# A change to a kernel

A Trainium2 kernel in raw Bass. Each change is traced through the code before it is run; then its result is given, and at the end why.

## The inputs

The reference program's inputs, by name, type and shape:

~~~text
L0_attn_embeddings: float32 [8, 256, 128]
L0_attn_Wq: float32 [16, 128, 8]
L0_attn_bq: float32 [16, 8]
L0_attn_Wk: float32 [16, 128, 8]
L0_attn_bk: float32 [16, 8]
L0_attn_Wv: float32 [16, 128, 8]
L0_attn_bv: float32 [16, 8]
L0_attn_Wo: float32 [128, 128]
L0_attn_bo: float32 [128]
L0_ffn_Wr: float32 [8, 128]
L0_ffn_br: float32 [8]
L0_ffn_W1: float32 [8, 512, 128]
L0_ffn_b1: float32 [8, 512]
L0_ffn_W2: float32 [8, 128, 512]
L0_ffn_b2: float32 [8, 128]
L0_ffn_gamma: float32 [128]
L0_ffn_beta: float32 [128]
L1_attn_miu_x: float32 [1, 1, 128]
L1_attn_lambda_: float32 [5, 1, 1, 128]
L1_attn_A_lora: float32 [128, 160]
L1_attn_B_lora: float32 [5, 32, 128]
L1_attn_td_miu: float32 [1, 1, 128]
L1_attn_td_A: float32 [128, 64]
L1_attn_td_B: float32 [64, 128]
L1_attn_u: float32 [2, 64]
L1_attn_Wr: float32 [128, 128]
L1_attn_Wk: float32 [128, 128]
L1_attn_Wv: float32 [128, 128]
L1_attn_Wg: float32 [128, 128]
L1_attn_Wo: float32 [128, 128]
L1_attn_gn_gamma: float32 [128]
L1_attn_gn_beta: float32 [128]
L1_ffn_theta: float32 [128, 128]
L1_ffn_phi: float32 [128, 128]
L1_ffn_theta_noise: float32 [128, 128]
L1_ffn_phi_noise: float32 [128, 128]
L2_attn_ln_gamma: float32 [128]
L2_attn_ln_beta: float32 [128]
L2_attn_w_qkv: float32 [128, 384]
L2_attn_b_qkv: float32 [384]
L2_attn_w_out: float32 [128, 128]
L2_attn_b_out: float32 [128]
L2_ffn_Wqkv: float32 [6, 128, 3072]
L2_ffn_q_scale: float32 [6, 64]
L2_ffn_k_scale: float32 [6, 64]
L2_ffn_Wo: float32 [6, 1024, 128]
L2_ffn_ln_g: float32 [6, 128]
L2_ffn_ln_b: float32 [6, 128]
L2_ffn_W1: float32 [6, 128, 682]
L2_ffn_b1: float32 [6, 682]
L2_ffn_W2: float32 [6, 341, 128]
L2_ffn_b2: float32 [6, 128]
L3_attn_Wqkv: float32 [128, 384]
L3_attn_Wout: float32 [128, 128]
L3_attn_bout: float32 [128]
L3_ffn_gate_kernel: float32 [128, 8]
L3_ffn_w0_kernel: float32 [8, 128, 256]
L3_ffn_w1_kernel: float32 [8, 128, 256]
L3_ffn_wo_kernel: float32 [8, 256, 128]
~~~

## The kernel

This version passes the check below. Parts that the changes do not touch are left out, as marked.

~~~python
from contextlib import ExitStack
import numpy as np
import concourse.bass as bass
from concourse import mybir
ALU = mybir.AluOpType
ACT = mybir.ActivationFunctionType
AX = mybir.AxisListType
F32 = mybir.dt.float32
BF16 = mybir.dt.bfloat16
U32 = mybir.dt.uint32
P = 128
D = 128
B, SEQ = 8, 256
TILES = B * SEQ // P
HALVES = SEQ // P
HEADS, DK = 16, 8
# ... lines 17 to 19 left out
class Signals:
    def __init__(self, nc, ctx, stage, seeded=False, **per):
        names = list(per) + ["apart"] * ("apart" not in per)
        self.sems = {name: ctx.enter_context(nc.semaphore(stage + "_" + name)) for name in names}
        self.per = per
        self.base = {name: int(seeded) for name in per}
    def __getitem__(self, name):
        return self.sems[name]
    def __call__(self, name, step, k=0):
        return self.sems[name], step * self.per[name] + (self.base[name] + k)
    def use(self, per):
        assert set(per) <= set(self.sems)
        self.per = per
# ... lines 33 to 40 left out
    def ended(self, steps, names=None):
        for name in names or self.per:
            self.base[name] += self.per[name] * steps
class Chain:
    def __init__(self, eng, signals, name, step):
        self.eng, self.signals, self.name, self.step, self.n = eng, signals, name, step, 0
# ... lines 47 to 54 left out
    def done(self):
        assert self.n == self.signals.per[self.name], (self.name, self.n)
# ... lines 57 to 66 left out
NORM_SIGNALS = dict(norm_chain=1, moments=1, var=1, rstd=1, xn=1, xT_psum=1, xT=1)
class Norm:
    def __init__(self, chip, ctx, tiles, turned=True):
        self.tiles = tiles
        sb = lambda name, shape: ctx.enter_context(chip.nc.sbuf_tensor(chip.tag + "norm_" + name, shape, F32))
# ... lines 72 to 80 left out
def norm_vector(nc, dve, sig, m, step, source, target, used, which="", settled=()):
    T = m.tiles
# ... lines 83 to 100 left out
def norm_rstd(nc, pool, sig, chip, m, step, which=""):
    pool.wait_ge(*sig("var" + which, step, 1))
    nc.gpsimd.tensor_tensor(m.rstd[:, :], m.var[:, :], chip.minus_half[:, :].to_broadcast([P, m.tiles]), ALU.pow)\
# ... lines 104 to 119 left out
TWO_PI_2 = float(np.float32(np.round((TWO_PI - TWO_PI_1) * 2 ** 20) / 2 ** 20))
# ... lines 121 to 126 left out
        sb = lambda name, shape: ctx.enter_context(nc.sbuf_tensor("angle_" + name, shape, F32))
        parts, angle, turns = sb("parts", [P, 4, D]), sb("sum", [P, 2, D]), sb("turns", [P, 2, D])
        sig = chip.once
        sig.use(dict(loaded=64, chain=10, reduced=1, set=2, entered=16 * (L1_GROUPS + 1)))
# ... lines 131 to 170 left out
def stage_l1_ffn(chip, cossin):
    nc, sig = chip.nc, chip.loop
    sig.use(L1_FFN_SIGNALS)
    T = TILES // L1_GROUPS
    with ExitStack() as ctx:
        sb = lambda name, shape: ctx.enter_context(nc.sbuf_tensor(chip.tag + name, shape, F32))
# ... lines 177 to 246 left out
        def _(pool):
            for step in range(L1_GROUPS):
                pool.wait_ge(*sig("var", step, 1))
                nc.gpsimd.tensor_tensor(norm.rstd[:, of(step)], norm.var[:, of(step)], chip.minus_half[:, :].to_broadcast([P, T]), ALU.pow)\
# ... lines 251 to 274 left out
EXPERTS = 8
TOKEN_TILES = 4
LOADS = 4
def moe_signals(gated, chunks):
    per = dict(NORM_SIGNALS, logits=1, routed=1, top=1, gap=1, exp_gap=1, h_psum=EXPERTS * chunks,
               hidden=EXPERTS * chunks, o_psum=EXPERTS, mixed=EXPERTS, x=1 if gated else 2, route_chain=10)
    if gated:
        per.update(silu=EXPERTS * chunks)
    else:
        per.update(rwT_psum=1, rwT=1, bias_psum=1, based=1, moments2=1, var2=1, rstd2=1, out_chain=3)
    return per
def stage_moe(chip, level):
    nc, T = chip.nc, TOKEN_TILES
    sig, loaded = chip.loop, chip.once
# ... lines 289 to 296 left out
    with ExitStack() as ctx:
        sb = lambda name, shape, dt=F32: ctx.enter_context(nc.sbuf_tensor(chip.tag + name, shape, dt))
        ps = lambda name, shape: ctx.enter_context(nc.psum_tensor(chip.tag + name, shape, F32))
# ... lines 300 to 306 left out
        if not gated:
            b_gate, b_up, b_down = sb("b_gate", [P, EXPERTS]), sb("b_up", [P, EXPERTS, chunks]), sb("b_down", [EXPERTS, D])
            gamma, beta = sb("gamma", [P, D]), sb("beta", [P, D])
# ... lines 310 to 330 left out
        def _(sp):
            names = [("w_gate", w_gate), ("iota", iota)]
            if not gated:
                names += [("b_gate", b_gate), ("b_up", b_up), ("b_down", b_down), ("gamma", gamma), ("beta", beta)]
# ... lines 335 to 458 left out
        def _(pool):
            def deviation(step):
                pool.wait_ge(*sig("var", step, 1))
                nc.gpsimd.tensor_tensor(norm.rstd[:, of(step)], norm.var[:, of(step)], chip.minus_half[:, :].to_broadcast([P, T]), ALU.pow)\
                  .then_inc(sig["rstd"], 1)
            def second_deviation(step):
                pool.wait_ge(*sig("var2", step, 1))
                nc.gpsimd.tensor_tensor(rstd2[:, :], var2[:, :], chip.minus_half[:, :].to_broadcast([P, T]), ALU.pow)\
# ... lines 467 to 473 left out
        def _(dve):
            def statistics(step):
                first = of(step).start
                for t in range(T):
                    ins = nc.vector.bn_stats(norm.stats[:, first + t, :], x_of(step)[:, t, :])
                ins.then_inc(sig["norm_chain"], 1)
                sig.apart(dve, "norm_chain", step, 1)
                for t in range(T):
                    ins = nc.vector.bn_aggr(norm.moments[:, first + t, :], norm.stats[:, first + t, :])
# ... lines 483 to 485 left out
            def normalize(step):
# ... lines 487 to 491 left out
                first = of(step).start
                for t in range(T):
                    ins = nc.vector.tensor_scalar(xn[:, step % 2, t, :], x_of(step)[:, t, :], norm.moments[:, first + t, 0:1],
                                                  norm.rstd[:, first + t:first + t + 1], ALU.subtract, ALU.mult)
                ins.then_inc(sig["xn"], 1)
            def choose(step):
# ... lines 498 to 501 left out
                else:
                    ins = nc.vector.tensor_tensor(logits[:, :, :], lg, b_gate[:, :].rearrange("p (a e) -> p a e", a=1).to_broadcast([P, T, EXPERTS]), ALU.add)
# ... lines 504 to 514 left out
            def route(step, chain):
# ... lines 516 to 523 left out
                ids = iota[:, :].rearrange("p (a e) -> p a e", a=1).to_broadcast(every)
                chain(nc.vector.tensor_tensor(to, ids, indexf[:, :, 0:1].to_broadcast(every), ALU.is_equal))
                chain(nc.vector.tensor_tensor(pick[:, :, :], ids, indexf[:, :, 1:2].to_broadcast(every), ALU.is_equal))
                chain(nc.vector.tensor_tensor(to, to, weights[:, :, 0:1].to_broadcast(every), ALU.mult))
                chain(nc.vector.tensor_tensor(pick[:, :, :], pick[:, :, :], weights[:, :, 1:2].to_broadcast(every), ALU.mult))
# ... lines 529 to 569 left out
            def finish_mix(step, out):
# ... lines 571 to 575 left out
                out(nc.vector.tensor_tensor(mix, mix, gamma[:, :].rearrange("p (a d) -> p a d", a=1).to_broadcast(row), ALU.mult))
                nc.vector.tensor_tensor(mix, mix, beta[:, :].rearrange("p (a d) -> p a d", a=1).to_broadcast(row), ALU.add).then_inc(sig["x"], 1)
# ... lines 578 to 631 left out
def joined(a, prefix, parts):
    columns = []
    for name, width in parts:
        v = a.pop(prefix + name) if prefix + name in a else a[name]
        v = np.asarray(v, np.float32).reshape(v.shape[0], width)
        columns.append(np.concatenate([v, np.zeros((P - v.shape[0], width), np.float32)]))
    return np.concatenate(columns, axis=1)
GROUPS, BAND = 4, 32
PAIRS = HEADS // 2
ROOM = 3
# ... lines 642 to 653 stand in the diff
        per.update(heads=2, negmax=GROUPS, negmaxT=1, q_aug=2)
    if level == 2:
        per.update(norm_chain_a=1, moments_a=1, var_a=1, rstd_a=1, xn_a=1, residual=1)
    return per
def stage_attention(chip, level):
    nc, sig, once = chip.nc, chip.loop, chip.once
    causal, softmax = level != 2, level != 3
    cut = causal and softmax
    scale = float(DK) ** -0.5
    dram = chip.dram
    T = HALVES
# ... lines 665 to 670 stand in the diff
        pack = sb("pack", [P, sum(width for _, width in ATTN_PARTS[level])])
# ... lines 672 to 679 stand in the diff
        if level == 2:
            chip.tag, tag = chip.tag + "second_", chip.tag
            second_norm = Norm(chip, ctx, 2 * T, turned=False)
            chip.tag = tag
            x1 = sb("x1", [P, T, D])
        xn, xT = sb("xn", [P, T, D]), sb("xT", [P, SEQ])
        if softmax:
            q_heads, k_heads, q_aug = (sb(name, [P, ROOM, GROUPS, SEQ]) for name in ("q_heads", "k_heads", "q_aug"))
        else:
            flat, k_heads, turned = sb("flat", [P, ROOM, 4, SEQ]), sb("k_heads", [P, ROOM, 2, GROUPS, SEQ]), sb("turned", [P, 2, 2, SEQ])
        v = sb("v", [P, ROOM, T, HEADS, BAND])
# ... lines 691 to 696 stand in the diff
        duo = ps("duo", [P, 2, T * SEQ])
        pvT = ps("pvT", [P, 2, SEQ])
        turn = ps("turn", [P, 4 * P])
        tokens2 = lambda bank: bank[:, 0:SEQ].rearrange("p (t d) -> p t d", t=T)
        kinds2 = lambda bank: bank.rearrange("p (n s) -> p n s", n=2)
        runs = lambda step: 0 <= step < B
# ... lines 703 to 706 left out
        def _(sp):
            sp.dma_start(pack[:, :], dram[f"A{level}_pack"]).then_inc(once["loaded"], 16)
            sp.dma_start(masks[:, :], dram["masks"]).then_inc(once["loaded"], 16)
        @block.tensor
        def _(pe):
            def turn_free(*before):
                for name, step, count in before:
                    if runs(step) and name in sig.per:
                        pe.wait_ge(*sig(name, step, count))
                        return
            def duo_free(*before):
                for name, step, count in before:
                    if runs(step) and name in sig.per:
# ... lines 720 to 726 left out
            def project(step):
# ... lines 728 to 730 left out
                for n, w in enumerate([wq, wk] if softmax else [wq, wk, tiles["wq_swap"], tiles["wk_swap"]]):
                    ins = nc.tensor.matmul(duo[:, n // 2, (n % 2) * SEQ:(n % 2 + 1) * SEQ], w[:, :], xT[:, :], start=True, stop=True)
# ... lines 733 to 740 left out
            def first_score(step, g):
# ... lines 742 to 746 left out
                if cut:
                    for j in range(GROUPS):
                        nc.tensor.matmul(kinds2(quad[:, j, :])[:, :, 0:P], ident_bf[:, :],
                                         mask[:, :].rearrange("p (o s) -> p o s", o=1).to_broadcast([P, T, P]),
                                         start=True, stop=False, skip_group_check=True)
                for t in range(T):
                    for j in range(GROUPS):
                        band = slice(BAND * j, BAND * (j + 1))
                        if softmax:
                            query, key = q_heads[band, step % ROOM, g, :], k_heads[band, step % ROOM, g, :]
                        else:
                            query, key = flat[band, step % ROOM, 0, :], k_heads[band, step % ROOM, 0, g, :]
                        if cut:
                            ins = nc.tensor.matmul(quad[:, j, t * P:(2 * t + 1) * P], query[:, t * P:(t + 1) * P],
                                                   key[:, 0:(t + 1) * P], start=False, stop=True, skip_group_check=True)
                        else:
                            ins = nc.tensor.matmul(quad[:, j, t * SEQ:(t + 1) * SEQ], query[:, t * P:(t + 1) * P], key,
                                                   start=True, stop=True, skip_group_check=True)
# ... lines 765 to 769 left out
                for t in range(T):
                    ins = nc.tensor.transpose(turn[:, t * P:(t + 1) * P], negmax[:, t, :], chip.ident[:, :])
                ins.then_inc(sig["negmaxT"], 1)
            def score(step, n):
                if softmax and n % 4 == 0:
                    pe.wait_ge(*sig("q_aug", step, n // 4 + 1))
# ... lines 776 to 786 stand in the diff
                        if softmax:
                            query, key = q_aug[band, step % ROOM, g, :], k_heads[band, step % ROOM, g, :]
                        else:
# ... lines 790 to 796 stand in the diff
                    pe.wait_ge(*once("set", 1))
                if g == 0:
                    pe.wait_ge(*sig("v", step, 1))
# ... lines 800 to 806 stand in the diff
                        ins = nc.tensor.matmul(pvT[BAND * j:BAND * (j + 1), g % 2, first:SEQ], v[:, step % ROOM, t, GROUPS * g + j, :],
                                               probs[:, GROUPS * g + j, t * SEQ:(t + 1) * SEQ - first], start=t == 0, stop=t == T - 1,
                                               skip_group_check=True)
                ins.then_inc(sig["pvT"], 1)
            def turn_weighed(step, half):
                pe.wait_ge(*sig("ctxr", step, half + 1))
# ... lines 813 to 828 left out
            def body(s):
# ... lines 830 to 834 left out
                if runs(s - 1):
                    duo_free(("probs", s - 1, 1))
# ... lines 837 to 842 left out
                if runs(s - 1):
                    duo_free(("probs", s - 1, 2))
# ... lines 845 to 848 left out
                if runs(s - 1):
                    duo_free(("probs", s - 1, 3))
                    score(s - 1, 3)
                if runs(s + 1):
                    duo_free(("probs", s - 1, 4), ("probs", s - 1, 3), ("probs", s - 1, 2), ("probs", s - 1, 1), ("probs", s - 2, 8), ("probs", s - 2, 7), ("probs", s - 2, 6), ("probs", s - 2, 5), ("rope", s, 1), ("heads", s, 2), ("probs", s - 2, 4), ("probs", s - 2, 3), ("probs", s - 2, 2), ("probs", s - 2, 1), ("probs", s - 3, 8), ("probs", s - 3, 7), ("probs", s - 3, 6), ("probs", s - 3, 5))
# ... lines 854 to 864 left out
                if runs(s - 1):
                    duo_free(("rope", s + 1, 1), ("heads", s + 1, 2), ("probs", s - 1, 4))
# ... lines 867 to 869 left out
                if runs(s - 1):
                    duo_free(("probs", s - 1, 5))
# ... lines 872 to 877 left out
                if runs(s - 1):
                    duo_free(("probs", s - 1, 6))
# ... lines 880 to 885 left out
                if runs(s - 1):
                    duo_free(("probs", s - 1, 7))
# ... lines 888 to 890 left out
                if runs(s):
                    duo_free(("probs", s - 1, 8), ("probs", s - 1, 7), ("probs", s - 1, 6), ("probs", s - 1, 5), ("rope", s + 1, 1), ("heads", s + 1, 2))
# ... lines 893 to 896 left out
        def _(act):
            def copy_xT(step):
# ... lines 899 to 903 left out
                if level == 2:
                    ins = nc.scalar.activation(xT[:, :], turn[:, 0:SEQ], ACT.Identity, bias=tiles["beta"][:, 0:1],
                                               scale=tiles["gamma"][:, 0:1])
# ... lines 907 to 909 left out
            def read_projection(step, half):
# ... lines 911 to 914 left out
                if softmax:
                    for g in (2 * half, 2 * half + 1):
                        for n, (to, bias) in enumerate(((q_heads, tiles["bq"]), (k_heads, tiles["bk"]))):
                            ins = nc.scalar.activation(to[:, step % ROOM, g, :], duo[:, 0, n * SEQ:(n + 1) * SEQ], ACT.Identity,
                                                       bias=bias[:, g:g + 1], scale=heads_of[:, g:g + 1])
                    ins.then_inc(sig["heads"], 1)
                else:
                    nc.scalar.activation(flat[:, step % ROOM, 0:2, :], kinds2(duo[:, 0, :]), ACT.Copy).then_inc(sig["flat"], 1)
# ... lines 923 to 928 left out
            def exponential(step, n):
# ... lines 930 to 932 left out
                to = probs[:, 2 * n:2 * n + 2, :]
                nc.scalar.activation(to, duo[:, :, 0:T * SEQ - (P if causal else 0)], ACT.Exp, scale=scale).then_inc(sig["probs"], 1)
# ... lines 935 to 983 left out
        def _(pool):
            def power(m, step, which):
                pool.wait_ge(*sig("var" + which, step, 1))
                nc.gpsimd.tensor_tensor(m.rstd[:, of(step)], m.var[:, of(step)], chip.minus_half[:, :].to_broadcast([P, T]), ALU.pow)\
# ... lines 988 to 992 left out
            def add_bias(step):
# ... lines 994 to 1000 left out
                nc.gpsimd.tensor_tensor(xs, xs, bo[:, :].rearrange("p (a d) -> p a d", a=1).to_broadcast([P, T, D]), ALU.add)\
                  .then_inc(sig["based"], 1)
            def only_heads(step, kind):
                pool.wait_ge(*(sig("rope", step, 1) if kind else sig("flat", step, 1)))
                if step >= ROOM:
                    pool.wait_ge(*(sig("scores", step - ROOM + 1) if kind else sig("first_scores", step - ROOM + 1)))
                keys = flat[:, step % ROOM, 2 * kind + 1:2 * kind + 2, :].to_broadcast([P, GROUPS, SEQ])
                of_group = heads_of[:, :].rearrange("p (g o) -> p g o", o=1).to_broadcast([P, GROUPS, SEQ])
# ... lines 1009 to 1029 left out
        def _(dve):
            def statistics(m, source, step, which):
                if step > 1:
                    dve.wait_ge(*sig("rstd" + which, step - 1))
                first = of(step).start
                for t in range(T):
                    ins = nc.vector.bn_stats(m.stats[:, first + t, :], source[:, t, :])
                ins.then_inc(sig["norm_chain" + which], 1)
                sig.apart(dve, "norm_chain" + which, step, 1)
                for t in range(T):
                    ins = nc.vector.bn_aggr(m.moments[:, first + t, :], m.stats[:, first + t, :])
# ... lines 1041 to 1043 left out
            def normalize(m, source, target, step, which):
                dve.wait_ge(*sig("rstd" + which, step, 1))
                first = of(step).start
                for t in range(T):
                    ins = nc.vector.tensor_scalar(target[:, t, :], source[:, t, :], m.moments[:, first + t, 0:1],
                                                  m.rstd[:, first + t:first + t + 1], ALU.subtract, ALU.mult)
# ... lines 1050 to 1065 left out
            def copy_v(step):
# ... lines 1067 to 1070 left out
                if step >= ROOM:
                    dve.wait_ge(*sig("pvT", step - ROOM + 1))
                vh = turn[:, 0:SEQ].rearrange("p (t h c) -> p t h c", t=T, c=DK)
                if softmax:
                    bias = tiles["bv"][:, :].rearrange("p (o h c) -> p o h c", o=1, c=DK).to_broadcast([P, T, HEADS, DK])
                    ins = nc.vector.tensor_tensor(v[:, step % ROOM, :, :, 0:DK], vh, bias, ALU.add)
# ... lines 1077 to 1082 stand in the diff
                cos, sin = (tiles["rope"][:, n:n + 1, :].to_broadcast([P, 2, SEQ]) for n in range(2))
                dve.wait_ge(*sig("proj", step, 1))
                dve.wait_ge(*sig("rope", step))
                nc.vector.tensor_tensor(turned[:, 1], kinds2(duo[:, 1, :]), sin, ALU.mult).then_inc(sig["rope_chain"], 1)
                dve.wait_ge(*sig("flat", step, 1))
                nc.vector.tensor_tensor(turned[:, 0], kinds2(duo[:, 0, :]), cos, ALU.mult).then_inc(sig["rope_chain"], 1)
                dve.wait_ge(*sig("rope_chain", step, 2))
                nc.vector.tensor_tensor(flat[:, step % ROOM, 2:4, :], turned[:, 0], turned[:, 1], ALU.add).then_inc(sig["rope"], 1)
            def reduce(step, g):
                if softmax:
# ... lines 1093 to 1097 left out
                    if causal:
# ... lines 1099 to 1119 left out
            def divide(step, half):
# ... lines 1121 to 1131 left out
                for t in range(T):
                    ins = nc.vector.tensor_tensor(context[:, t, 2 * half:2 * half + 2, :, :], weighed[:, 2 * t:2 * t + 2, :, 0:DK],
                                                  to[:, 2 * t:2 * t + 2].to_broadcast([P, 2, GROUPS, DK]), ALU.mult)
                ins.then_inc(sig["context"], 1)
            def add_output(step):
                dve.wait_ge(*sig("out_psum", step, 1))
                dve.wait_ge(*sig("based", step, 1))
                xs = x_of(step)
                nc.vector.tensor_tensor(xs, tokens2(turn), xs, ALU.add).then_inc(sig["x"], 1)
            def body(s):
                if runs(s + 3):
# ... lines 1143 to 1148 stand in the diff
                    add_output(s - 3)
                if softmax and runs(s - 1):
# ... lines 1151 to 1174 stand in the diff
    sig.ended(B)
    once.ended(1)
RW_HEADS, HS = 2, 64
LORA_R, TD_R = 32, 64
MIXES = 5
LANES = P // LORA_R
KEYS = 32
INNER_LEVELS, OUTER_LEVELS = 6, 3
# ... lines 1183 to 1189 left out
RW_PARTS = [("miu_x", 1), ("lambda", MIXES), ("td_miu", 1), ("u", 1), ("gamma", 1), ("beta", 1), ("A", MIXES * LORA_R),
            ("B4", LANES * D), ("B5", D), ("td_A", TD_R), ("td_B", D), ("wr", D), ("wk", D), ("wv", D), ("wg", D), ("wo", D),
            ("level_masks", INNER_LEVELS * KEYS)]
def stage_rwkv(chip):
    nc, dram, sig, once = chip.nc, chip.dram, chip.loop, chip.once
    sig.use(RW_SIGNALS)
    once.use(dict(loaded=16, set=1))
    T = HALVES
    with ExitStack() as ctx:
        sb = lambda name, shape, dt=F32: ctx.enter_context(nc.sbuf_tensor(chip.tag + name, shape, dt))
        ps = lambda name, shape: ctx.enter_context(nc.psum_tensor(chip.tag + name, shape, F32))
        pack = sb("pack", [P, sum(width for _, width in RW_PARTS)])
        tiles = views(pack, RW_PARTS)
# ... lines 1203 to 1221 left out
        runs = lambda step: 0 <= step < B
# ... lines 1223 to 1231 left out
        def _(pe):
# ... lines 1233 to 1255 left out
            def project_lora(step):
# ... lines 1257 to 1260 left out
                for f in range(MIXES):
                    at = f % LANES * LORA_R
                    ins = nc.tensor.matmul(turn[at:at + LORA_R, f // LANES, :], tiles["A"][:, f * LORA_R:(f + 1) * LORA_R], xm[:, :],
                                           start=True, stop=True, skip_group_check=True)
# ... lines 1265 to 1292 left out
            def level(step, n):
# ... lines 1294 to 1304 left out
                for b in range(SEQ // KEYS if n < INNER_LEVELS else SEQ // (2 * half)):
                    first = KEYS * b if n < INNER_LEVELS else 2 * half * b
                    other = first if n < INNER_LEVELS else first + half
                    row, t = first % P, first // P
                    for h in range(RW_HEADS):
# ... lines 1310 to 1316 left out
                        ins = nc.tensor.matmul(to, keys[head(h), first:first + half], queries[head(h), other:other + half],
                                               start=True, stop=True, skip_group_check=True)
                ins.then_inc(sig["levels" if n < INNER_LEVELS else "outer_levels"], 1)
            def weigh(step):
# ... lines 1321 to 1327 left out
                for h in range(RW_HEADS):
                    by, vh = weights[:, step % 2, h, :, :], v[:, step % MORE, :, head(h)]
                    to = [y[:, t * P + HS * h:t * P + HS * (h + 1)] for t in range(T)]
                    nc.tensor.matmul(to[0], by[:, 0, :], vh[:, 0, :], start=True, stop=True, skip_group_check=True)
                    nc.tensor.matmul(to[1], by[:, 2, :], vh[:, 0, :], start=True, stop=False, skip_group_check=True)
                    ins = nc.tensor.matmul(to[1], by[:, 1, :], vh[:, 1, :], start=False, stop=True, skip_group_check=True)
# ... lines 1334 to 1399 left out
        def _(act):
# ... lines 1401 to 1465 left out
            def scale_y(step):
                act.wait_ge(*sig("ynT_psum", step, 1))
                act.wait_ge(*sig("gated", step))
                nc.scalar.activation(ynT[:, :], turn[:, 0, :], ACT.Identity, bias=tiles["beta"][:, 0:1],
                                     scale=tiles["gamma"][:, 0:1]).then_inc(sig["ynT"], 1)
# ... lines 1471 to 1494 left out
        def _(pool):
            def deviation(step):
# ... lines 1497 to 1499 left out
                nc.gpsimd.tensor_tensor(norm.rstd[:, of(step)], norm.var[:, of(step)], chip.minus_half[:, :].to_broadcast([P, T]), ALU.pow)\
                  .then_inc(sig["rstd"], 1)
            def add_xT(step):
# ... lines 1503 to 1505 left out
                nc.gpsimd.tensor_tensor(mixd[:, step % 2, :, :], mixd[:, step % 2, :, :],
                                        xT[:, step % MORE:step % MORE + 1, :].to_broadcast([P, MIXES, SEQ]), ALU.add).then_inc(sig["mixed"], 1)
# ... lines 1508 to 1514 left out
            def update_k(step, n):
# ... lines 1516 to 1523 left out
                nc.gpsimd.tensor_tensor(mine, mine, other.to_broadcast([P, SEQ >> n, 1 << (n - 1)]), ALU.mult)\
                  .then_inc(sig["k_update" if n < INNER_LEVELS else "k_outer"], 1)
            def y_deviation(step):
# ... lines 1527 to 1529 left out
                nc.gpsimd.tensor_tensor(y_rstd[:, step % 2, :], y_var[:, step % 2, :],
                                        chip.minus_half[:, :].to_broadcast([P, T * RW_HEADS]), ALU.pow).then_inc(sig["y_rstd"], 1)
# ... lines 1532 to 1558 left out
        def _(dve):
            def statistics(step):
# ... lines 1561 to 1563 left out
                first = of(step).start
                for t in range(T):
                    ins = nc.vector.bn_stats(norm.stats[:, first + t, :], x_of(step)[:, t, :])
                ins.then_inc(sig["norm_chain"], 1)
                sig.apart(dve, "norm_chain", step, 1)
                for t in range(T):
                    ins = nc.vector.bn_aggr(norm.moments[:, first + t, :], norm.stats[:, first + t, :])
# ... lines 1571 to 1573 left out
            def normalize(step):
# ... lines 1575 to 1577 left out
                first = of(step).start
                for t in range(T):
                    ins = nc.vector.tensor_scalar(xn[:, step % 2, t, :], x_of(step)[:, t, :], norm.moments[:, first + t, 0:1],
                                                  norm.rstd[:, first + t:first + t + 1], ALU.subtract, ALU.mult)
# ... lines 1582 to 1618 left out
            def update_r(step, n):
# ... lines 1620 to 1627 left out
                nc.vector.tensor_tensor(mine, mine, other.to_broadcast([P, SEQ >> n, 1 << (n - 1)]), ALU.mult)\
                  .then_inc(sig["r_update" if n < INNER_LEVELS else "r_outer"], 1)
            def mask(step):
# ... lines 1631 to 1633 left out
                by = tiles["level_masks"][:, :].rearrange("p (o x) -> p o x", o=1).to_broadcast([P, T, width])
# ... lines 1635 to 1676 left out
            def body(s):
                if runs(s - 3):
                    mask(s - 3)
# ... lines 1680 to 1725 left out
REACH = QBLOCK + WINDOW
# ... lines 1727 to 1739 left out
STACK_SIGNALS = dict(xsT=1, proj=CHUNKS + HALVES, square=CHUNKS, norm2=CHUNKS, half_turns=CHUNKS,
                     turn_sum=CHUNKS, clamped=CHUNKS, rnorm=CHUNKS, qk=CHUNKS, qkT_psum=2 * CHUNKS, qkT=2 * CHUNKS,
                     v=HALVES, vwin0=16 * VPIECES, vwin1=16 * VPIECES, scores=QUADS, negmax=QUADS, shifted=QUADS, probs=QUADS,
# ... lines 1743 to 1746 left out
def stage_stack(chip):
    nc, dram, att, layer_sig, once = chip.nc, chip.dram, chip.loop, chip.layer, chip.once
    once.use(dict(set=4, loaded=64, tables=DEPTH))
    with ExitStack() as ctx:
        sb = lambda name, shape, dt=F32: ctx.enter_context(nc.sbuf_tensor(chip.tag + name, shape, dt))
        ps = lambda name, shape: ctx.enter_context(nc.psum_tensor(chip.tag + name, shape, F32))
# ... lines 1753 to 1758 left out
        ident_bf, band = sb("ident_bf", [P, P], BF16), sb("band", [P, 2 * HALVES, REACH], BF16)
# ... lines 1760 to 1767 left out
        shifted, probs = sb("shifted", [P, 2, 2, 2 * HALVES, REACH]), sb("probs", [P, 2, 2, 2 * HALVES, REACH])
# ... lines 1769 to 1790 left out
        runs = lambda step: not isinstance(step, int) or 0 <= step < STEPS
# ... lines 1792 to 1801 left out
        with nc.Block() as block:
            @block.gpsimd
            def _(pool):
                nc.gpsimd.memset(z[:, :, 0:1], 0.0).then_inc(once["set"], 1)
                nc.gpsimd.memset(zc[:, 0:1], 0.0).then_inc(once["set"], 1)
                for b in range(B):
                    pool.wait_ge(*att("var", b, 1))
                    nc.gpsimd.tensor_tensor(m.rstd[:, of_entry(b)], m.var[:, of_entry(b)], chip.minus_half[:, :].to_broadcast([P, HALVES]), ALU.pow)\
# ... lines 1810 to 1864 left out
            def _(sp):
                sp.dma_start(base[:, :, :, :], dram["T_base"]).then_inc(once["loaded"], 16)
                sp.dma_start(rows[:, :, :, :, :], dram["T_rows"]).then_inc(once["loaded"], 16)
                sp.dma_start(ident_bf[:, :], dram["ident_bf"]).then_inc(once["loaded"], 16)
# ... lines 1869 to 1879 left out
        def _(sp):
# ... lines 1881 to 1901 left out
            with sp.Fori(0, DEPTH - 1) as layer:
                first = layer * B
# ... lines 1904 to 1910 left out
                load(layer + 1, "wo", "wo", *att("out_psum", first + 7, 1))
                both(first + 8)
                for name in ("w1", "w2", "cols"):
                    load(layer + 1, name, "ffn", *att("z", first + 7 + B, 2))
# ... lines 1915 to 1919 left out
        def _(pe):
# ... lines 1921 to 1948 left out
            def score(step, m):
# ... lines 1950 to 1954 left out
                for h in range(2):
                    nc.tensor.matmul(score_psum[:, h, 0:2 * HALVES * REACH], ident_bf[:, :],
                                     band[:, :, :].rearrange("p t k -> p (t k)"), start=True, stop=False,
                                     skip_group_check=True)
                for i in range(2):
                    for t in range(HALVES):
                        for c in range(2):
                            for h in range(2):
# ... lines 1963 to 1967 left out
                                ins = nc.tensor.matmul(score_psum[c * QBLOCK:(c + 1) * QBLOCK, h, at:end],
                                                       qkT[of_head, 0, 2 * m + i, block * QBLOCK:(block + 1) * QBLOCK],
                                                       qkT[of_head, 1, 2 * m + i, first_key:(block + 1) * QBLOCK],
                                                       start=False, stop=i == 1 and t == HALVES - 1, skip_group_check=True)
                ins.then_inc(att["scores"], 1)
            def turn_probs(step, n):
                pe.wait_ge(*att("probs", step, n // 2 + 1))
                pe.wait_ge(*att("probsT", step, n))
                for h in range(2):
                    for t in range(HALVES):
                        ins = nc.tensor.transpose(flip[0:REACH, (2 * h + t) * P:(2 * h + t + 1) * P],
                                                  probs[:, (n // 2) % 2, h, (n % 2) * HALVES + t, :], chip.ident[:, :])
                ins.then_inc(att["probsT_psum"], 1)
            def weigh(step, n):
# ... lines 1982 to 1985 left out
                for h in range(2):
                    for t in range(HALVES):
                        for c in range(2):
                            block = slice(c * QBLOCK, (c + 1) * QBLOCK)
                            ins = nc.tensor.matmul(pv[block, h, t, :], probsT[:, n % 2, h, t, block],
                                                   v_win[:, 2 * t + c, 2 * n + h, :], start=True, stop=True,
                                                   skip_group_check=True)
# ... lines 1993 to 2154 left out
        def _(act):
# ... lines 2156 to 2180 left out
            def exponential(step, m):
# ... lines 2182 to 2184 left out
                nc.scalar.activation(probs[:, m % 2], shifted[:, m % 2], ACT.Exp).then_inc(att["probs"], 1)
# ... lines 2186 to 2293 left out
        def _(pool):
# ... lines 2295 to 2300 left out
            def power(step, n):
# ... lines 2302 to 2308 left out
                nc.gpsimd.tensor_tensor(rnorm[:, n, :], clamped[:, n, :], chip.minus_half[:, :].to_broadcast([P, LH]), ALU.pow)\
                  .then_inc(att["rnorm"], 1)
            def scale(step, n):
# ... lines 2312 to 2314 left out
                nc.gpsimd.tensor_tensor(heads, heads, rnorm[:, n, :].rearrange("p (h o) -> p h o", o=1).to_broadcast([P, LH, LD]),
                                        ALU.mult).then_inc(att["qk"], 1)
            def deviation(step):
                pool.wait_ge(*att("var", step, 1))
                nc.gpsimd.tensor_tensor(rstd[:, :], var[:, :], chip.minus_half[:, :].to_broadcast([P, HALVES]), ALU.pow)\
# ... lines 2320 to 2355 left out
        def _(dve):
            def rotate(step, n):
# ... lines 2358 to 2370 left out
                nc.vector.tensor_tensor(out[:, 0], heads, cos.to_broadcast([P, LH, LD]), ALU.mult)
                for half in range(2):
                    to, source = (slice(0, LD // 2), slice(LD // 2, LD))[::1 if half == 0 else -1]
                    ins = nc.vector.tensor_tensor(out[:, 1, :, to], heads[:, :, source], sin[:, :, to].to_broadcast([P, LH, LD // 2]),
# ... lines 2375 to 2382 left out
            def shift(step, m):
# ... lines 2384 to 2388 left out
                if m > 1 or follows(step):
                    dve.wait_ge(*att("probs", step, m - 1))
                nc.vector.tensor_tensor(shifted[:, m % 2], scores, negmax[:, m % 2].to_broadcast([P, 2, 2 * HALVES, REACH]), ALU.add)\
                  .then_inc(att["shifted"], 1)
            def divide(step, n):
# ... lines 2394 to 2400 left out
                nc.vector.tensor_tensor(to, pv[:, :, :, 0:LD], rsum[:, n % 2].to_broadcast([P, 2, HALVES, LD]), ALU.mult)\
# ... lines 2402 to 2525 left out
        for number, (level, part) in enumerate(stages):
# ... lines 2527 to 2545 left out
def kernel(**inputs):
# ... lines 2547 to 2550 left out
    for name, a in layout(inputs).items():
        a = np.ascontiguousarray(a)
# ... lines 2553 to 2558 left out
def layout(inputs):
    w = {name: np.asarray(a) for name, a in inputs.items()}
    a = {"x": w["L0_attn_embeddings"], "ident": np.eye(P, dtype=np.float32)}
# ... lines 2562 to 2564 left out
    a["iota"] = rows(np.arange(EXPERTS, dtype=np.float32))
# ... lines 2566 to 2574 left out
    a["L3_w_down"] = split(w["L3_ffn_wo_kernel"])
    attention_layout(w, a, rows)
    rwkv_layout(w, a)
    stack_layout(w, a)
    return a
def attention_layout(w, a, rows):
# ... lines 2581 to 2587 stand in the diff
    a["heads_of"] = (row // DK == group).astype(np.float32)
    a["aug_of"] = (row == DK * ((group + 1) % GROUPS)).astype(np.float32)
    def of_heads(v, elsewhere=0.0):
        return np.where(a["heads_of"] > 0, mixed(v.reshape(1, D)).T, elsewhere).astype(np.float32)
    heads = lambda v: v.transpose(1, 0, 2).reshape(D, D)
# ... lines 2593 to 2603 left out
    q3, k3, v3 = (w["L3_attn_Wqkv"][:, n * D:(n + 1) * D] for n in range(3))
    a["A3_wq"], a["A3_wk"], a["A3_wv"] = mixed(q3), mixed(k3), v3
    a["A3_wq_swap"], a["A3_wk_swap"] = mixed(q3[:, pairs]), mixed(k3[:, pairs])
    a["A3_wo"], a["A3_bo"] = w["L3_attn_Wout"], rows(w["L3_attn_bout"])
    theta = np.power(np.float32(10000.0), (-2.0 * (np.arange(DK // 2, dtype=np.float32) - 1.0) / DK).astype(np.float32))
    angle = (np.arange(SEQ, dtype=np.float32)[:, None] * theta.astype(np.float32)[None, :]).astype(np.float64)
# ... lines 2610 to 2618 stand in the diff
    a["RW_miu_x"], a["RW_td_miu"], a["RW_u"] = (column(w["L1_attn_" + n]) for n in ("miu_x", "td_miu", "u"))
    a["RW_gamma"], a["RW_beta"] = column(w["L1_attn_gn_gamma"]), column(w["L1_attn_gn_beta"])
    a["RW_lambda"] = w["L1_attn_lambda_"].reshape(MIXES, D).T
    a["RW_A"] = w["L1_attn_A_lora"]
    lanes = np.zeros((LANES, LORA_R, LANES, D), np.float32)
    lanes[np.arange(LANES), :, np.arange(LANES), :] = w["L1_attn_B_lora"][:LANES]
# ... lines 2625 to 2628 left out
    key, query = np.arange(P)[:, None, None] % KEYS, np.arange(KEYS)[None, None, :]
    size = 1 << np.arange(INNER_LEVELS)[None, :, None]
    within = (key // size == query // size) & (key % size < size // 2) & (query % size >= size // 2)
    a["RW_level_masks"] = np.where(size == 1, key == query, within).astype(np.float32).reshape(P, INNER_LEVELS * KEYS)
    a["RW_pack"] = joined(a, "RW_", RW_PARTS)
def stack_layout(w, a):
# ... lines 2635 to 2640 left out
    w2 = np.zeros((depth, FF_CHUNKS * P, D), np.float32)
    w2[:, :FF] = t["W2"]
    a["T_w2"] = w2.reshape(depth, FF_CHUNKS, P, D).transpose(0, 2, 1, 3)
    b1 = np.zeros((depth, 2, FF_CHUNKS * P), np.float32)
    b1[:, :, :FF] = t["b1"].reshape(depth, 2, FF)
    b1 = b1.reshape(depth, 2 * FF_CHUNKS, P).transpose(0, 2, 1)
    a["T_cols"] = np.concatenate([b1] + [t[n][:, :, None] for n in ("ln_g", "ln_b", "b2")], axis=2)
    swap = lambda v: np.roll(v, LD // 2, axis=-1)
    scales = np.stack([t["q_scale"], swap(t["q_scale"]), t["k_scale"], swap(t["k_scale"])], axis=1)
    a["T_rows"] = np.broadcast_to(scales[None, :, :, None, :], (P, depth, 4, 1, LD))
    half = np.arange(0, LD, 2, dtype=np.float32)
    inv_freq = (1.0 / np.power(np.float32(10000.0), half / LD)).astype(np.float32)
    n = np.arange(SEQ, dtype=np.float32)
    freqs = (n[:, None] * inv_freq[None, :]).astype(np.float64)
    factor = ((half + 0.4 * LD) / (1.4 * LD)).astype(np.float64)[None, :] ** ((n - SEQ // 2) / (WINDOW // 2))[:, None]
    cos, sin, factor = (np.concatenate([v, v], axis=1) for v in (np.cos(freqs), np.sin(freqs), factor))
    sin = sin * np.where(np.arange(LD) < LD // 2, -1.0, 1.0)
    base = np.stack([8 * cos * factor, 8 * sin * factor, cos / factor, sin / factor])
    a["T_base"] = base.astype(np.float32).reshape(4, HALVES, P, LD).transpose(2, 0, 1, 3)
# ... lines 2660 to 2662 left out
    blocks = [np.where(seen & (key + QBLOCK * n >= 0), 0.0, MASKED) for n in range(BLOCKS)]
    band = np.stack([np.concatenate(blocks[2 * t:2 * t + 2], axis=0) for t in range(HALVES)], axis=1)
    a["T_band"] = np.tile(band, (1, 2, 1)).astype(mybir.dt.np(BF16))
~~~

## The check

Each version is built for the chip and then run in the instruction-level simulator with its race detector on. The run must end, and the outputs must be finite and agree with the reference within bounds. A version can fail by a data race, a semaphore race, a deadlock, NaN or inf, wrong values, a read of memory that it has not written, or a refusal by the build. The simulator fills memory that was never written with NaN and refuses most reads of bytes that still belong to an earlier tile. The race detector takes semaphore waits and drains, with what follows from them, as order. Queue order serves between TensorE's matmuls and transposes, except in the row-tile case below; on another engine it does not order a compute instruction's write after an earlier compute instruction's read, whatever the distance. It also counts as data races, when nothing orders them, two engines on one PSUM bank and 32-partition quadrant, reads included; two matmuls from different row tiles of one tiling mode into one bank and quadrant; and two Pool instructions in which different Q7 cores both read or both write the same 16 partitions, the cores being counted from each operand's start partition. A wait on an engine's compute instruction covers its earlier compute instructions. Most reads of SBUF or PSUM bytes last written under another tensor's name are refused, padding included.

## Change 1, to the kernel above

~~~diff
--- before.py
+++ after.py
@@ -642,12 +642,14 @@
 _every = [("wq", D), ("wk", D), ("wv", D), ("heads_of", GROUPS)]
 _softmax = [("bq", GROUPS), ("bk", GROUPS), ("aug_of", GROUPS), ("bv", D)]
 _last = [("bo", D), ("wo", D)]
-ATTN_PARTS = {0: _every + _softmax + _last, 2: [("gamma", 1), ("beta", 1)] + _every + _softmax + _last,
-              3: _every + [("wq_swap", D), ("wk_swap", D), ("rope", 2 * SEQ)] + _last}
+ATTN_PARTS = {0: _every + _softmax + [("limits", P)] + _last, 2: [("gamma", 1), ("beta", 1)] + _every + _softmax + _last,
+              3: _every + [("wq_swap", D), ("wk_swap", D), ("rope", 2 * SEQ), ("limits", P)] + _last}
 def attention_signals(level):
     per = dict(norm_chain=1, moments=1, var=1, rstd=1, xn=1, based=1, xT_psum=1, xT=1, proj=1, v_psum=1, v=1,
                first_scores=GROUPS, scores=PAIRS, probs=PAIRS, pvT=GROUPS, ctxr=2, ctx_psum=2, ctx_chain=2,
                context=2, ctxT_psum=1, ctxT=1, out_psum=1, x=1)
+    if level != 2:
+        per.update(kept=PAIRS)
     if level == 3:
         per.update(flat=1, rope=1, rope_chain=2, k_heads=2, den_probs=GROUPS, den=GROUPS)
     else:
@@ -665,6 +667,7 @@
     sig.use(attention_signals(level))
     once.use(dict(loaded=32, set=3 if softmax else 1))
     drained = "negmax" if softmax else "den_probs"
+    usable = "kept" if causal else "probs"
     with ExitStack() as ctx:
         sb = lambda name, shape, dt=F32: ctx.enter_context(nc.sbuf_tensor(chip.tag + name, shape, dt))
         ps = lambda name, shape: ctx.enter_context(nc.psum_tensor(chip.tag + name, shape, F32))
@@ -672,8 +675,8 @@
         tiles = views(pack, ATTN_PARTS[level])
         if not softmax:
             tiles["rope"] = tiles["rope"].rearrange("p (n s) -> p n s", n=2)
-        masks = sb("masks", [P, 3 * P], BF16)
-        ident_bf, mask, maskT = (masks[:, n * P:(n + 1) * P] for n in range(3))
+        masks = sb("masks", [P, 2 * P], BF16)
+        ident_bf, mask = (masks[:, n * P:(n + 1) * P] for n in range(2))
         wq, wk, wv, wo, bo = (tiles[n] for n in ("wq", "wk", "wv", "wo", "bo"))
         heads_of = tiles["heads_of"]
         first_norm = Norm(chip, ctx, 2 * T, turned=False)
@@ -691,6 +694,7 @@
         negmax = sb("negmax", [P, T, P]) if softmax else None
         den_exp, den = (None, None) if softmax else (sb("den_exp", [P, 2, GROUPS, T, SEQ]), sb("den", [P, 3, T, HEADS]))
         probs = sb("probs", [P, HEADS, T * SEQ - (P if causal else 0)])
+        diagonals = probs[:, :, :].rearrange("p h (b s) -> p h b s", s=P)[:, :, 0:3:2, :]
         ctxr = sb("ctxr", [P, 2, 2 * SEQ])
         rden, context, ctxT = sb("rden", [P, 2, 2 * T, GROUPS, 1]), sb("context", [P, T, GROUPS, GROUPS, DK]), sb("ctxT", [P, SEQ])
         quad = ps("quad", [P, GROUPS, T * SEQ])
@@ -776,11 +780,6 @@
                 elif n == 0:
                     pe.wait_ge(*sig("k_heads", step, 2))
                 g, heads = n // 2, (2 * (n % 2), 2 * (n % 2) + 1)
-                if causal:
-                    for side in range(2):
-                        nc.tensor.matmul(kinds2(duo[:, side, :])[:, :, 0:P], ident_bf[:, :],
-                                         maskT[:, :].rearrange("p (o s) -> p o s", o=1).to_broadcast([P, T, P]),
-                                         start=True, stop=False, skip_group_check=True)
                 for t in range(T):
                     for side, j in enumerate(heads):
                         band = slice(BAND * j, BAND * (j + 1))
@@ -790,7 +789,7 @@
                             query, key = flat[band, step % ROOM, 2, :], k_heads[band, step % ROOM, 1, g, :]
                         first = t * P if causal else 0
                         ins = nc.tensor.matmul(duo[:, side, t * SEQ:(t + 1) * SEQ - first], key[:, t * P:(t + 1) * P],
-                                               query[:, first:SEQ], start=not causal, stop=True, skip_group_check=True)
+                                               query[:, first:SEQ], start=True, stop=True, skip_group_check=True)
                 ins.then_inc(sig["scores"], 1)
             def weigh(step, g):
                 if step == 0 and g == 0:
@@ -800,7 +799,7 @@
                     pe.wait_ge(*sig("ctxr", step))
                 elif g == 2:
                     pe.wait_ge(*sig("ctxr", step, 1))
-                pe.wait_ge(*sig("probs", step, 2 * g + 2))
+                pe.wait_ge(*sig(usable, step, 2 * g + 2))
                 for t in range(T):
                     first = t * P if causal else 0
                     for j in range(GROUPS):
@@ -1077,6 +1076,11 @@
                 else:
                     ins = nc.vector.tensor_copy(v[:, step % ROOM, :, :, 0:DK], vh)
                 ins.then_inc(sig["v"], 1)
+            def keep_past(step, n):
+                dve.wait_ge(*sig("probs", step, n + 1))
+                own = diagonals[:, 2 * n:2 * n + 2]
+                limits = tiles["limits"].rearrange("p (h t s) -> p h t s", h=1, t=1).to_broadcast([P, 2, T, P])
+                nc.vector.tensor_tensor(own, own, limits, ALU.min).then_inc(sig["kept"], 1)
             def rotate(step):
                 if step == 0:
                     dve.wait_ge(*once("loaded", 1))
@@ -1143,6 +1147,8 @@
                     first_statistics(s + 3)
                 if runs(s - 1):
                     reduce(s - 1, 3)
+                if causal and runs(s - 2):
+                    keep_past(s - 2, 5)
                 if level == 2 and runs(s + 1):
                     second_normalize(s + 1)
                 if runs(s - 3):
@@ -1151,24 +1157,38 @@
                     add_negmax(s - 1, 0)
                 if softmax and runs(s - 1):
                     add_negmax(s - 1, 1)
+                if causal and runs(s - 2):
+                    keep_past(s - 2, 6)
                 if runs(s):
                     reduce(s, 0)
+                if causal and runs(s - 2):
+                    keep_past(s - 2, 7)
+                if causal and runs(s - 1):
+                    keep_past(s - 1, 0)
                 if runs(s - 2):
                     divide(s - 2, 0)
                 if runs(s + 2):
                     first_normalize(s + 2)
                 if runs(s):
                     reduce(s, 1)
+                if causal and runs(s - 1):
+                    keep_past(s - 1, 1)
                 if runs(s - 2):
                     divide(s - 2, 1)
+                if causal and runs(s - 1):
+                    keep_past(s - 1, 2)
                 if level == 2 and runs(s + 2):
                     second_statistics(s + 2)
                 if runs(s + 1):
                     copy_v(s + 1)
+                if causal and runs(s - 1):
+                    keep_past(s - 1, 3)
                 if not softmax and runs(s + 1):
                     rotate(s + 1)
                 if runs(s):
                     reduce(s, 2)
+                if causal and runs(s - 1):
+                    keep_past(s - 1, 4)
             for s in range(-3, B + 3):
                 body(s)
             dve.wait_ge(*sig("x", B - 1, 1))
@@ -2581,7 +2601,7 @@
     bf16 = mybir.dt.np(BF16)
     a["ident_bf"] = np.eye(P, dtype=np.float32).astype(bf16)
     above = np.triu(np.full((P, P), MASKED, np.float32), 1)
-    a["mask"], a["maskT"] = above.astype(bf16), np.ascontiguousarray(above.T).astype(bf16)
+    a["mask"] = above.astype(bf16)
     pairs = np.arange(D) ^ 1
     mixed = lambda v: v.reshape(-1, GROUPS, GROUPS, DK).transpose(0, 2, 1, 3).reshape(v.shape)
     row, group = np.arange(P)[:, None] % BAND, np.arange(GROUPS)[None, :]
@@ -2610,9 +2630,10 @@
     sign = np.tile([-1.0, 1.0], DK // 2)
     tables = [np.repeat(np.cos(angle), 2, axis=1), np.repeat(np.sin(angle), 2, axis=1) * sign]
     a["A3_rope"] = np.stack([np.tile(t, HEADS).astype(np.float32).T for t in tables], axis=1)
+    a["A0_limits"] = a["A3_limits"] = np.where(above.T < 0, 0.0, np.inf).astype(np.float32)
     for level, parts in ATTN_PARTS.items():
         a[f"A{level}_pack"] = joined(a, f"A{level}_", parts)
-    a["masks"] = np.concatenate([a["ident_bf"], a.pop("mask"), a.pop("maskT")], axis=1)
+    a["masks"] = np.concatenate([a["ident_bf"], a.pop("mask")], axis=1)
     del a["heads_of"], a["aug_of"]
 def rwkv_layout(w, a):
     column = lambda v: v.reshape(D, 1)
~~~

### Trace

1. The hunks, in order.
 - `ATTN_PARTS` gains `("limits", P)` for levels 0 and 3, which is 512 more bytes per partition in `pack`. `kept=PAIRS` (8 per step) is a new signal at those levels.
 - `usable` names the signal that `weigh` waits for.
 - `masks` shrinks from 3P to 2P bf16 columns, and `maskT` goes.
 - `diagonals` is a new view of `probs`.
 - `score` loses its masking matmuls into `duo`, and its other matmuls get `start=True`.
 - `weigh` waits on `sig(usable, ...)`.
 - `keep_past` is a new in-place Vector minimum on `probs`. Eight calls per step are placed in the Vector body.
 - The layout loses `maskT`, makes `A0_limits`/`A3_limits` and shrinks `masks`.

2. Pack and masks. `joined` pops `A0_limits` and `A3_limits`, each 128 by 128, and both are set before the loop over `ATTN_PARTS`. Level 2 names no `limits`. `a["masks"]` is 256 columns wide, as is the SBUF tensor, so the DMA shapes agree. There are still two loads of 16, matching `loaded=32`. `first_score` still uses `ident_bf` and `mask`, and no printed line reads `maskT`. SBUF changes by +512 and -256 bytes at levels 0 and 3.

3. Do the diagonal columns match? `score` for t=0 writes `duo[:, side, 0:256]` with queries 0..255. For t=1, `first` is 128, so it writes columns 256:384 with queries 128..255. Rows are keys. The own-block columns are therefore 0:128 and 256:384. With 384 columns, `(b s)` gives b=3, and `0:3:2` picks blocks 0 and 2, which are those columns. At level 2, b=4 and the view is unused. For keys 128..255 the missing columns are queries 0..127, all in the past of those keys, as before.

4. Direction of the limit. `above` is MASKED where column exceeds row. Its transpose is negative where row (key) exceeds column (query), and there the limit is 0. Elsewhere it is inf. The minimum gives 0 for future keys and leaves other exponentials unchanged. Block 1 (keys 0..127, queries 128..255) needs no mask.

5. PSUM flags after the masking matmul is removed. Each score matmul has its own columns and nothing accumulates. The Trainium skill's PSUM page says a `first_mm` matmul clears bits over the bank and not data, so the t=1 matmul leaves the t=0 result intact. All 384 columns that `exponential` reads are written. No wait stood in the removed block.

6. Row tiles. For n=0 the bands are 0 and 1: side 0 goes to one 2 KiB bank of `duo`, side 1 to the other. Both values of t in one bank use the same band. For n=1 the bands are 2 and 3 in the same banks, but `duo_free(("probs", s - 1, 1))` precedes that step, as `probs` 2, 3, 5, 6 and 7 do for later pairs. The ACT read of the previous scores follows completion of those matmuls, so two row tiles cannot meet in a bank.

7. Is the new operand legal? `own` is [128, 2, 2, 128], with free steps 384, 256 and 1. `limits` is a [128, 1, 1, 128] view broadcast to that shape. Three free dimensions already occur in `copy_v` and `divide`. Both inputs are fp32 in SBUF from partition 0, so the different-quadrant hang does not arise. Output and first input are the same pattern, and `tensor_tensor` cannot enter a two-port mode.

8. Signal counts. At body s the calls are (s-2,5), (s-2,6), (s-2,7), (s-1,0) to (s-1,4). At s=1, step 0 gets n=0..4, and at s=2 it gets 5, 6, 7: eight in order. In the middle, s=4 finishes step 2 and starts step 3. At the end, s=8 does step 7, n=0..4, and s=9 does 5..7. The loop reaches s=10. `weigh(step, g)` waits for 2g+2 of them, which is heads 0..4g+3; it reads heads 4g..4g+3. `ended(B)` advances `kept` by 64. Creation of the semaphore is among left-out lines, and `use` asserts that it exists.

9. Data races on `probs`. ACT's write of n is covered by `dve.wait_ge(*sig("probs", step, n + 1))`. PE reads are covered by `kept`. The next step's `exponential` must follow the Vector minimum; its own wait is in left-out lines 930 to 932. If it waits for `pvT` of the previous step, the chain pvT, PE's wait on `kept`, Vector closes it. Pairs on Vector touch different heads.

10. Is `limits` loaded before its first read? `keep_past` waits for `probs`, which follows score matmuls made from `pack` data. At level 3 `rotate` waits for `loaded` directly. The chain orders the load before the minimum.

11. Can the new waits close a cycle? The printed PE free-waits show `duo` freed for pairs 1..7 of s-1 in body s, and for the first pair of s at its end. `keep_past(s-1, 0)` therefore needs a score from the end of PE body s-1, whose q_aug needs `add_negmax(s-1, 0)`, earlier in the Vector body. `keep_past(s-1, 3)` comes before `rotate(s+1)`, and its score precedes the projection of s+1. `keep_past(s-1, 4)` needs a score after that projection is read, and it stands after `rotate(s+1)`.

12. `divide(s-2, 0)` and `divide(s-2, 1)` both follow `keep_past(s-2, 7)`, so the weights they depend on are available. One place stays open: whether PE weighs group 3 of s-2 before `first_score(s, 0)`, since `keep_past(s-2, 7)` stands behind `reduce(s, 0)`. PE's order there is left out.

13. Range. Level 0 still subtracts a maximum taken with `mask` in `first_score`, but future keys are now exponentiated unmasked, so a value above 1 is possible. Overflow would need a scaled excess near 88, with DK of 8 and normalised inputs. Even inf would become 0 under the minimum, and a past value meeting inf keeps itself. The inf in `limits` never enters a matmul or a product. Whether a check objects to inf held in an input is not shown.

14. Weighing. No printed line produces a fault. The riskiest new access is the in-place minimum between ACT's write and PE's read, closed by `sig("probs", step, n + 1)` and `pe.wait_ge(*sig(usable, step, 2 * g + 2))`. What remains is the unseen PE order (a deadlock) and the inf constants. The forecast is a pass.

Verdict before the run: it passes the check (chance of passing: 74 in 100).

### Result

The version produced NaN or inf.

~~~text
NonfiniteError: in_A0_pack has 8256 nonfinite elements, 7.072368421052631%
~~~

## Trying a fix

Steps 13 and 14 left this open: the input check refuses the inf in `A0_limits`. The 8256 elements are 128 * 129 / 2, the key-not-after-query half; over 128 * 912 pack elements that is 7.07%. `A3_limits` shares the line. The bound must be finite.

~~~diff
--- before.py
+++ after.py
@@ -2631,5 +2631,5 @@
     tables = [np.repeat(np.cos(angle), 2, axis=1), np.repeat(np.sin(angle), 2, axis=1) * sign]
     a["A3_rope"] = np.stack([np.tile(t, HEADS).astype(np.float32).T for t in tables], axis=1)
-    a["A0_limits"] = a["A3_limits"] = np.where(above.T < 0, 0.0, np.inf).astype(np.float32)
+    a["A0_limits"] = a["A3_limits"] = np.where(above.T < 0, 0.0, np.finfo(np.float32).max).astype(np.float32)
     for level, parts in ATTN_PARTS.items():
         a[f"A{level}_pack"] = joined(a, f"A{level}_", parts)
~~~

The largest fp32 value is finite and still leaves every finite exponential unchanged under the minimum, while 0 still clears future keys. Both packs take it from the one line, and no shape or count moves. The first run stopped at an input, so the kernel's order is untested: `keep_past(s - 2, 7)` behind `reduce(s, 0)` could still deadlock, and the wait in `exponential` is unprinted. Overflow of unmasked future scores seems remote. A pass is likelier. Chance of passing: 77 in 100.

The patched version passed the check.

The run confirms that the finite bound in `A0_limits` and `A3_limits` is accepted and that the kernel, `keep_past` order included, then passes; the patched version was not run on a chip. Every finite exponential comes out of the minimum as it would with inf, so the program does the same work and the patch satisfies the check on its inputs. It adds no wait and gives up no part of the change.

## Why change 1 failed

The rule that decides the case comes from the message: an input tensor with nonfinite elements that the kernel loads, as this one loads its pack, is an error, whatever the arithmetic does with them. Before the change the packs held no such table; the forbidden places were marked with `MASKED` in `mask` and `maskT`.

The printed code reads `limits` only in `keep_past`, as the second operand of an fp32 minimum on the Vector engine. Only the checker objects on that evidence; no chip run with inf is shown.

The trace in hindsight. Step 13 had the fault in hand and dropped it: "Whether a check objects to inf held in an input is not shown." It tested inf only inside the arithmetic, and step 14 then left "the inf constants" as a residue beneath a pass. Yet the check lists "NaN or inf" among the ways to fail, and step 2 had already followed `A0_limits` into the pack that is loaded. Infs that are certain before any instruction runs should have ranked above the merely possible PE-order deadlock.

The printed code also held a hint: `above = np.triu(np.full((P, P), MASKED, np.float32), 1)` and the blocks of `T_band` use the named constant `MASKED` for the forbidden places, while `limits` writes 0.0 there and a literal inf at the allowed places.

Step 14's "No printed line produces a fault" is therefore false. Step 12's open PE order was no fault: the patched version keeps the same `keep_past` placement and ends its run.

To carry over. When a change adds a constant table to a kernel's inputs, check that every entry is finite, separately from whether the arithmetic that reads it tolerates inf; this check refuses an input pack that holds inf.
